# A change to a kernel

A Trainium2 kernel in raw Bass. Each change is traced through the code before it is run; then its result is given, and at the end why.

## The inputs

From the reference program:

~~~python
kernel_name = 'mk_adj_preln_d4_adj_r2_7f1a68'
~~~

The reference program's inputs, by name, type and shape:

~~~text
x: float32 [128, 64, 128]
adj: float32 [64, 64]
L0_gnn_W1: float32 [256, 128]
L0_gnn_b1: float32 [256]
L0_gnn_g1: float32 [256]
L0_gnn_be1: float32 [256]
L0_gnn_W2: float32 [128, 256]
L0_gnn_b2: float32 [128]
L0_gnn_g2: float32 [128]
L0_gnn_be2: float32 [128]
L1_gnn_Wg0: float32 [128, 128]
L1_gnn_bg0: float32 [128]
L1_gnn_Wg1: float32 [128, 128]
L1_gnn_bg1: float32 [128]
L1_gnn_Wih: float32 [4, 512, 128]
L1_gnn_Whh: float32 [4, 512, 128]
L1_gnn_bih: float32 [4, 512]
L1_gnn_bhh: float32 [4, 512]
L2_gnn_w1_loop: float32 [128, 128]
L2_gnn_w1_neigh: float32 [128, 128]
L2_gnn_b1: float32 [128]
L2_gnn_w2_loop: float32 [128, 128]
L2_gnn_w2_neigh: float32 [128, 128]
L2_gnn_b2: float32 [128]
L3_gnn_W: float32 [128, 128]
L3_gnn_a: float32 [256, 1]
~~~

## The kernel

This version passes the check below. Parts that the changes do not touch are left out, as marked.

~~~python
from contextlib import ExitStack
import concourse.bass as bass
from concourse import mybir
NB, T, D = 128, 64, 128
P = 128
TOK = NB * T
TILES = TOK // P
GT = 4
GC = GT * P
GB = GC // T
NG = TOK // GC
HALVES = 2
PASSES = 4
GATE_I, GATE_F, GATE_G, GATE_O = range(4)
EPS = 1e-5
# ... lines 16 to 21 left out
AX_X = mybir.AxisListType.X
(M_W1A, M_W1B, M_W2A, M_W2B, M_WG0, M_WG1, M_L1, M_N1, M_L2, M_N2, M_W3, M_W3T, M_EYE) = range(13)
N_MATS = 13
V_B1, V_G1, V_BE1, V_B2, V_G2, V_BE2, V_C1, V_A1, V_A2, V_BIH = 0, 2, 4, 6, 7, 8, 9, 10, 11, 12
V_BHH = V_BIH + 4 * PASSES
N_VECS = V_BHH + 4 * PASSES
R_BG0, R_BG1, R_C2 = range(3)
N_ROWS = 3
UNIT_W = {1: 8, 2: 8, 3: 7, 4: 8}
UNITS = {p: (T // p) // UNIT_W[p] for p in UNIT_W}
UC = 8 * NB
def past(eng, semaphore, value):
    if isinstance(value, int) and value <= 0:
        return
    eng.wait_ge(semaphore, value)
def each_group(eng, stages, unroll=2):
    depth = max(lag for lag, _ in stages)
    first = depth + 2
    turns = (NG - first) // unroll
    for t in range(first):
        for lag, stage in stages:
            if 0 <= t - lag < NG:
                stage(t - lag, (t - lag) % unroll)
    if turns > 0:
        with eng.Fori(0, turns) as turn:
            for t in range(first, first + unroll):
                for lag, stage in stages:
                    stage(turn * unroll + (t - lag), (t - lag) % unroll)
    for t in range(first + unroll * max(turns, 0), NG + depth):
        for lag, stage in stages:
            if 0 <= t - lag < NG:
                stage(t - lag, (t - lag) % unroll)
def build(nc, x_d, adj_d, adjt_d, mats_d, lstm_d, vecs_d, rows_d, out_d):
    ctx = ExitStack()
    with ctx:
        def sb(name, shape, dt=F32, scope=ctx):
            return scope.enter_context(nc.sbuf_tensor(name, shape, dt))
        def sem(name):
            return ctx.enter_context(nc.semaphore(name))
        X = sb("X", [P, TOK])
        mats = sb("mats", [P, N_MATS, P])
        vecs = sb("vecs", [P, N_VECS])
        rows = sb("rows", [P, N_ROWS, P])
        A = sb("A", [P, P])
        AT = sb("AT", [P, P])
        AhatT = sb("AhatT", [P, P])
        An = sb("An", [P, P])
        Dinv = sb("Dinv", [P, P])
        bg0_agg = sb("bg0_agg", [P, P])
        c2_half = sb("c2_half", [P, P])
        s2_rep = sb("s2_rep", [P, P])
        mask_bf = sb("mask_bf", [P, P], BF16)
        eye_bf = sb("eye_bf", [P, P], BF16)
# ... lines 75 to 87 stand in the diff
            Y1 = sb("Y1", [P, HALVES, TOK], scope=zone)
# ... lines 89 to 98 stand in the diff
            wh = sb("wh", [P, 4, GC], scope=zone)
        gates = sb("gates", [P, 5, UC])
        cell = sb("cell", [P, 3, UC])
        s_hi = sb("s_hi", [P, 3, UC], F32R)
        s_lo = sb("s_lo", [P, 3, UC], F32R)
        PS = ctx.enter_context(nc.psum_tensor("PS", [P, 8, GC], F32))
        def group(buf, g):
            return buf[:, bass.ds(g * GC, GC)]
        def tiles(ap):
            return ap.rearrange("p (i c) -> p i c", i=GT)
        def per_tile(buf, g):
            return buf[:, bass.ds(g * GT, GT)].unsqueeze(2).broadcast_to([P, GT, P])
        def repeated(ap, n):
            return ap.unsqueeze(1).broadcast_to([P, n, ap.shape[1]])
        def tile(ap, i):
            return ap[:, i * P:(i + 1) * P]
        names = {}
        def s(name):
            if name not in names:
# ... lines 118 to 143 stand in the diff
                sp.dma_start(group(out_d, g), group(X, g)).then_inc(x_out, 16)
            sp.wait_ge(x_out, 16 * NG)
        def lstm_cols(h, p, j, u, w0, w):
            v = h[:, 0:(T // p) * p, :].rearrange("q (w p) b -> q w p b", p=p)
            return v[:, bass.ds(u * UNIT_W[p] + w0, w), j, :]
        def lstm_order(eng, step):
            step(1, 0, 0, 0, 0, 0)
            with eng.Fori(1, UNITS[1]) as u:
# ... lines 152 to 158 left out
            with eng.Fori(1, UNITS[2] // 2) as pair:
# ... lines 160 to 162 left out
            for p in (3, 4):
                for j in range(p):
                    with eng.Fori(0, UNITS[p]) as u:
# ... lines 166 to 170 left out
        def slot(gate):
            return PS[:, 2 * gate:2 * gate + 2, :].rearrange("p k c -> p (k c)")
        def two(stage):
            return lambda g, q: stage(g, q % 2)
        def staging(ph):
# ... lines 176 to 232 stand in the diff
                if j > 0:
                    pool.wait_ge(s("f_done"), nf + 1)
                    nc.gpsimd.tensor_tensor(c, c, gates[:, GATE_F, 0:w * NB], ALU.mult).then_inc(s("fc_done"), 1)
                pool.wait_ge(s("hi_done"), n + 1)
                full = gates[:, GATE_O, 0:w * NB]
                if j == p - 1:
                    out, hi = lstm_cols(h_lo, p, j, u, 0, w), lstm_cols(h_hi, p, j, u, 0, w)
                    full = full.rearrange("q (w b) -> q w b", b=NB)
                else:
                    out, hi = s_lo[:, su, 0:w * NB], s_hi[:, su, 0:w * NB]
# ... lines 243 to 267 stand in the diff
                nc.scalar.copy(dst, PS[:, bank, :]).then_inc(done, 1)
            def l0_hidden(g, par):
                act.wait_ge(s("l0_w"), g + 1)
                for m in range(HALVES):
                    last = nc.scalar.activation(Y1[:, m, bass.ds(g * GC, GC)], PS[:, 2 + 2 * m + par, :], ACT.Identity,
                                                bias=vecs[:, V_B1 + m:V_B1 + m + 1])
                last.then_inc(s("l0_y"), 1)
            each_group(act, [
                (0, lambda g, par: evacuate(g, par, par, st[:, 2, par, :], s("l0_agg"), s("l0_w"), s("l0_e"))),
                (1, l0_hidden)])
            act.wait_ge(s("bn1_ready"), 1)
            def l0_act(g, par):
                past(act, s("l0b_w"), g - 1)
                for m in range(HALVES):
                    last = nc.scalar.activation(st[:, 4 + m, par, :], Y1[:, m, bass.ds(g * GC, GC)], ACT.Relu,
                                                bias=bn[:, m, 5:6], scale=bn[:, m, 4:5])
                last.then_inc(s("l0b_r"), 1)
            each_group(act, [(0, l0_act)])
# ... lines 286 to 295 stand in the diff
                nc.scalar.activation(st[:, 4, par, :], st[:, 3, par, :], ACT.Relu).then_inc(s("l1_r"), 1)
            def relu2(g, par):
                act.wait_ge(s("l1_agg2"), g + 1)
                src = PS[:, 6 + par, :].rearrange("p (b t) -> p b t", t=T)
# ... lines 300 to 308 stand in the diff
                for gate, name, func in ((GATE_G, "g", ACT.Tanh), (GATE_I, "i", ACT.Sigmoid),
                                         (GATE_F, "f", ACT.Sigmoid), (GATE_O, "o", ACT.Sigmoid)):
                    m = n
                    if gate == GATE_F:
# ... lines 313 to 316 left out
                    past(act, s({"g": "c_ready", "i": "c_ready", "f": "fc_done", "o": "h_ready"}[name]), m)
                    col = (p - 1) * 4 + gate
                    nc.scalar.activation(gates[:, gate, 0:w], slot(gate)[:, 0:w], func,
                                         bias=gate_bias[:, col:col + 1]).then_inc(s(name + "_done"), 1)
                act.wait_ge(s("c_ready"), n + 1)
# ... lines 322 to 339 stand in the diff
                for i in range(GT):
                    last = nc.scalar.activation(tile(st_more[:, 0, par, :], i), tile(st_again[:, 5, par, :], i), ACT.Exp,
                                                bias=small[:, par, 1, i:i + 1], accum_out=small[:, par, 2, i:i + 1])
                last.then_inc(s("l3_p"), 1)
            def values(g, q):
                act.wait_ge(s("l3_w"), g + 1)
# ... lines 346 to 361 stand in the diff
            dve.wait_ge(s("setup"), 1)
            nc.vector.reduce_sum(deg[:, 2:3], Dinv[:], AX_X).then_inc(s("setup"), 1)
            nc.vector.scalar_tensor_tensor(deg[:, 3:4], deg[:, 0:1], 1.0, deg[:, 1:2], ALU.add, ALU.add)
# ... lines 365 to 370 stand in the diff
            nc.vector.tensor_tensor(gate_bias[:], vecs[:, V_BIH:V_BHH], vecs[:, V_BHH:N_VECS], ALU.add)
            dve.wait_ge(s("dinv_ready"), 1)
            nc.vector.tensor_scalar(Dinv[:], eye, deg[:, 5:6], None, ALU.mult).then_inc(s("dinv_diag"), 1)
            dve.wait_ge(s("setup_mm"), 3)
            nc.vector.tensor_scalar(AhatT[:], PS[:, 0, 0:P], deg[:, 5:6], None, ALU.mult).then_inc(s("ahat_ready"), 1)
            nc.vector.tensor_copy(bg0_agg[:], PS[:, 1, 0:P])
# ... lines 377 to 400 stand in the diff
                nc.vector.tensor_tensor(bn[:, k, 4:5], bn[:, k, 3:4], vecs[:, gamma:gamma + 1],
                                        ALU.mult).then_inc(s("bn_chain"), 1)
                dve.wait_ge(s("bn_chain"), 2 * k + 1)
# ... lines 404 to 410 stand in the diff
            for m in range(HALVES):
                batch_norm(m, V_G1 + m, V_BE1 + m, "bn1")
            dve.wait_ge(s("bn1_rstd"), 1)
# ... lines 414 to 420 stand in the diff
                                        ALU.add).then_inc(s("l0b_y"), 1)
            def out_stats(g, par):
                dve.wait_ge(s("l0b_y"), g + 1)
                nc.vector.bn_stats(ystats[:, 2, bass.ds(g, 1), :], group(Y2, g)).then_inc(s("l0b_st"), 1)
            each_group(dve, [(0, out_bias), (1, out_stats)])
            dve.wait_ge(s("l0b_st"), NG)
            nc.vector.bn_aggr(bn[:, 2, 0:2], ystats[:, 2, :, :]).then_inc(s("bn_aggr"), 1)
            dve.wait_ge(s("bn_aggr"), 3)
# ... lines 429 to 454 stand in the diff
                past(dve, s("l1_agg2"), g - 1)
                nc.vector.tensor_tensor(tiles(st[:, 5, par, :]), tiles(PS[:, 4 + par, :]),
                                        repeated(rows[:, R_BG1, :], GT), ALU.add).then_inc(s("l1_u"), 1)
            def low_part(g, par):
                dve.wait_ge(s("l1_hi"), g + 1)
                src = PS[:, 6 + par, :].rearrange("p (b t) -> p b t", t=T)
                hi, lo = (h[:, :, bass.ds(g * GB, GB)].rearrange("p t b -> p b t") for h in (h_hi, h_lo))
# ... lines 462 to 469 stand in the diff
                gi, gg, go, tc = (gates[:, k, 0:w * NB] for k in (GATE_I, GATE_G, GATE_O, 4))
                c = cell[:, su, 0:w * NB]
                dve.wait_ge(s("g_done"), n + 1)
                dve.wait_ge(s("i_done"), n + 1)
                if j == 0:
                    nc.vector.tensor_tensor(c, gi, gg, ALU.mult).then_inc(s("c_ready"), 1)
                else:
                    nc.vector.tensor_tensor(gi, gi, gg, ALU.mult).then_inc(s("ig_done"), 1)
                    dve.wait_ge(s("ig_done"), nf + 1)
                    dve.wait_ge(s("fc_done"), nf + 1)
                    nc.vector.tensor_tensor(c, c, gi, ALU.add).then_inc(s("c_ready"), 1)
                dve.wait_ge(s("o_done"), n + 1)
                dve.wait_ge(s("tc_done"), n + 1)
                nc.vector.tensor_tensor(go, go, tc, ALU.mult).then_inc(s("hf_done"), 1)
                dve.wait_ge(s("hf_done"), n + 1)
                if j == p - 1:
                    nc.vector.tensor_copy(lstm_cols(h_hi, p, j, u, 0, w),
                                          go.rearrange("q (w b) -> q w b", b=NB)).then_inc(s("hi_done"), 1)
                else:
# ... lines 489 to 498 stand in the diff
                                               ALU.add).then_inc(s("l2_half"), 1)
            def conv2_bias(g, par):
                dve.wait_ge(s("l2_c2"), g + 1)
                nc.vector.scalar_tensor_tensor(tiles(st_more[:, 0, par, :]), tiles(PS[:, 6 + par, :]), 0.5,
                                               repeated(c2_half[:], GT), ALU.mult, ALU.add).then_inc(s("l2_v"), 1)
            def conv2_out(g, par):
                dve.wait_ge(s("l2_v"), g + 1)
                dve.wait_ge(s("l2_half"), g + 1)
# ... lines 507 to 517 stand in the diff
                dve.wait_ge(s("l3_s1"), g + 1)
# ... lines 519 to 533 stand in the diff
                past(dve, s("l3_pn"), g - 1)
                nc.vector.reciprocal(small[:, par, 3, :], small[:, par, 2, :]).then_inc(s("l3_rinv"), 1)
            def result(g, par):
                dve.wait_ge(s("l3_att"), g + 1)
# ... lines 538 to 544 stand in the diff
            def per_token_tile(bank, data, rhs, first=True):
                for i in range(GT):
                    last = mm(tile(PS[:, bank, :], i), tile(data, i), rhs, start=first and i == 0, stop=i == GT - 1,
                              skip_group_check=True)
                return last
            def turned(bank, data):
                for i in range(GT):
                    last = nc.tensor.transpose(tile(PS[:, bank, :], i), tile(data, i), eye)
                return last
            pe.wait_ge(mats_in, 16)
            pe.wait_ge(vecs_in, 32)
            pe.wait_ge(adj_in, 64)
            mm(PS[:, 1, 0:P], rows[:, R_BG0, :], AT[:], start=True, stop=True).then_inc(s("setup_mm"), 1)
            mm(PS[:, 2, 0:2], mats[:, M_W3T, :], vecs[:, V_A1:V_A2 + 1], start=True, stop=True).then_inc(s("setup_mm"), 1)
            pe.wait_ge(s("dinv_diag"), 1)
            mm(PS[:, 0, 0:P], An[:], Dinv[:], start=True, stop=True).then_inc(s("setup_mm"), 1)
            pe.wait_ge(s("setup_ps"), 2)
            pe.wait_ge(s("ahat_ready"), 1)
            def l0_aggregate(g, par):
                pe.wait_ge(s("l0_h"), g + 1)
                past(pe, s("l0_e"), g - 1)
                per_token_tile(par, st[:, 1, par, :], AhatT[:]).then_inc(s("l0_agg"), 1)
            def l0_hidden(g, par):
                pe.wait_ge(s("l0_e"), g + 1)
                past(pe, s("l0_y"), g - 1)
                for m in range(HALVES):
                    last = mm(PS[:, 2 + 2 * m + par, :], mats[:, M_W1A + m, :], st[:, 2, par, :], start=True, stop=True)
                last.then_inc(s("l0_w"), 1)
            each_group(pe, [(0, l0_aggregate), (1, l0_hidden)])
            def l0_out(g, par):
                pe.wait_ge(s("l0b_r"), g + 1)
                past(pe, s("l0b_y"), g - 1)
                for m in range(HALVES):
                    last = mm(PS[:, 6 + par, :], mats[:, M_W2A + m, :], st[:, 4 + m, par, :], start=m == 0,
# ... lines 579 to 600 stand in the diff
                per_token_tile(4 + par, st[:, 4, par, :], mats[:, M_WG1, :]).then_inc(s("l1_w1"), 1)
            def l1_agg2(g, par):
# ... lines 603 to 609 stand in the diff
                w = UNIT_W[p]
                if p == 2 and j == 0:
                    pe.wait_ge(s("h_ready"), u * 2 + 2)
# ... lines 613 to 618 left out
                for gate, name in ((GATE_G, "g"), (GATE_I, "i"), (GATE_F, "f"), (GATE_O, "o")):
                    if gate == GATE_F and j == 0:
                        continue
                    past(pe, s(name + "_done"), nf if gate == GATE_F else n)
                    parts = ((w_hi, 0), (w_hi, 1), (w_lo, 0))
                    for w0 in range(0, w, 4):
# ... lines 625 to 629 left out
                                      for wt, k in parts]
                        for k, (lhs, rhs) in enumerate(terms):
                            last = mm(out, lhs, rhs, start=k == 0, stop=k == len(terms) - 1)
# ... lines 633 to 644 stand in the diff
                per_token_tile(2, st_again[:, 2, par, :], mats[:, M_N1, :]).then_inc(s("l2_n1"), 1)
            def l2_c1(g, par):
                pe.wait_ge(s("l2_n1e"), g + 1)
                past(pe, s("l2_r"), g - 1)
                mm(PS[:, 4 + par, :], mats[:, M_L1, :], st_again[:, 2, par, :], start=True, stop=False,
                   skip_group_check=True)
                per_token_tile(4 + par, st_again[:, 3, par, :], AT[:], first=False).then_inc(s("l2_c1"), 1)
            def l2_n2(g, par):
                pe.wait_ge(s("l2_r"), g + 1)
                past(pe, s("l2_n2e"), g)
                per_token_tile(3, st_again[:, 4, par, :], mats[:, M_N2, :]).then_inc(s("l2_n2"), 1)
            def l2_c2(g, par):
                pe.wait_ge(s("l2_n2e"), g + 1)
                past(pe, s("l2_v"), g - 1)
# ... lines 659 to 666 stand in the diff
                turned(0, st_again[:, 1, par, :]).then_inc(s("l3_t"), 1)
            def l3_products(g, par):
                pe.wait_ge(s("l3_e"), g + 1)
                past(pe, s("l3_we"), g)
                per_token_tile(1, st_again[:, 2, par, :], mats[:, M_W3, :]).then_inc(s("l3_w"), 1)
                past(pe, s("l3_z"), g)
                mm(PS[:, 3 + par, :], s2_rep[:], st_again[:, 2, par, :], start=True, stop=False, skip_group_check=True)
                mm(tiles(PS[:, 3 + par, :]), eye_bf[:], repeated(mask_bf[:], GT), start=False, stop=True,
                   skip_group_check=True)
                for i in range(GT):
                    last = mm(PS[:, 2, i:i + 1], tile(st_again[:, 2, par, :], i), Wa[:, 0:1], start=i == 0,
                              stop=i == GT - 1, skip_group_check=True)
                last.then_inc(s("l3_s"), 1)
            def l3_turn_probs(g, par):
                pe.wait_ge(s("l3_pn"), g + 1)
                past(pe, s("l3_pt"), g)
                turned(5, st_more[:, 1, par, :]).then_inc(s("l3_t2"), 1)
            def l3_attend(g, q):
                par = q % 2
                pe.wait_ge(s("l3_pt"), g + 1)
                pe.wait_ge(s("l3_we"), g + 1)
                past(pe, s("l3_x"), g - 1)
                for i in range(GT):
# ... lines 690 to 696 stand in the diff
    from concourse.bass_utils import run_bass_kernel_spmd
    a = {k: np.asarray(v) for k, v in inputs.items()}
    def square(m):
        return m.reshape(P, -1)
    w2t = a["L0_gnn_W2"].T
    mats = np.stack([
        a["L0_gnn_W1"].T[:, 0:P], a["L0_gnn_W1"].T[:, P:2 * P], w2t[0:P], w2t[P:2 * P],
        a["L1_gnn_Wg0"], a["L1_gnn_Wg1"], a["L2_gnn_w1_loop"], a["L2_gnn_w1_neigh"], a["L2_gnn_w2_loop"],
        a["L2_gnn_w2_neigh"], a["L3_gnn_W"], a["L3_gnn_W"].T, np.eye(P, dtype=np.float32)], axis=1)
    lstm = np.stack([a["L1_gnn_Wih"], a["L1_gnn_Whh"]], axis=1).reshape(PASSES, 2, 4, P, P)
    lstm = lstm.transpose(4, 0, 1, 2, 3).reshape(P, PASSES, 8, P)
    columns = [a["L0_gnn_b1"], a["L0_gnn_g1"], a["L0_gnn_be1"], a["L0_gnn_b2"], a["L0_gnn_g2"], a["L0_gnn_be2"],
               a["L2_gnn_b1"], a["L3_gnn_a"], a["L1_gnn_bih"], a["L1_gnn_bhh"]]
    vecs = np.concatenate([c.reshape(-1, P) for c in columns], axis=0).T
    rows = np.stack([a["L1_gnn_bg0"], a["L1_gnn_bg1"], a["L2_gnn_b2"]])
    x = a["x"].reshape(TILES, P, D).transpose(1, 0, 2).reshape(P, TOK)
    arrays = {"x": x, "adj": a["adj"], "adjt": a["adj"].T, "mats": mats, "lstm": lstm, "vecs": vecs, "rows": rows}
# ... lines 714 to 716 left out
    out = nc.dram_tensor("out", (P, TOK), F32, kind="ExternalOutput").ap()
# ... lines 718 to 720 left out
    return np.ascontiguousarray(y.reshape(P, TILES, D).transpose(1, 0, 2).reshape(NB, T, D))
~~~

## The check

Each version is built for the chip and then run in the instruction-level simulator with its race detector on. The run must end, and the outputs must be finite and agree with the reference within bounds. A version can fail by a data race, a semaphore race, a deadlock, NaN or inf, wrong values, a read of memory that it has not written, or a refusal by the build. The simulator fills memory that was never written with NaN and refuses most reads of bytes that still belong to an earlier tile.

## Change 1, to the kernel above

~~~diff
--- before.py
+++ after.py
@@ -75,13 +75,14 @@
         Wa = sb("Wa", [P, 2])
         gate_bias = sb("gate_bias", [P, 4 * PASSES])
         deg = sb("deg", [P, 8])
-        half_neg = sb("half_neg", [P, TILES])
-        stats = sb("stats", [P, TILES, 6])
-        ln = sb("ln", [P, 8, TILES])
-        mean, rstd = ln[:, 0, :], ln[:, 1, :]
+        half_neg = sb("half_neg", [P, GT])
+        mean = sb("mean", [P, TILES])
+        rstd = sb("rstd", [P, TILES])
+        tstats = sb("tstats", [P, 2, GT, 6])
+        lnv = sb("lnv", [P, 2, 6, GT])
         ystats = sb("ystats", [P, HALVES + 1, NG, 6])
         bn = sb("bn", [P, HALVES + 1, 8])
-        small = sb("small", [P, 2, 4, GT])
+        small = sb("small", [P, 2, 5, GT])
         w_hi = sb("w_hi", [P, PASSES, 8, P], F32R)
         w_lo = sb("w_lo", [P, PASSES, 8, P], F32R)
         with ExitStack() as zone:
@@ -89,10 +90,10 @@
         h_hi = sb("h_hi", [P, T, NB], F32R)
         h_lo = sb("h_lo", [P, T, NB], F32R)
         with ExitStack() as zone:
-            st = st_0 = sb("st", [P, 6, 2, GC], scope=zone)
+            st = st_0 = sb("st", [P, 7, 2, GC], scope=zone)
             with ExitStack() as inner:
-                raw_w = sb("raw_w", [P, PASSES, 8, P], scope=inner)
-            Y2 = sb("Y2", [P, TOK], scope=zone)
+                Y2 = sb("Y2", [P, TOK], scope=inner)
+            raw_w = sb("raw_w", [P, PASSES, 8, P], scope=zone)
         with ExitStack() as zone:
             st_again = sb("st_again", [P, 6, 2, GC], scope=zone)
             st_more = sb("st_more", [P, 3, 2, GC], scope=zone)
@@ -118,26 +119,22 @@
                 names[name] = sem(name)
             return names[name]
         mats_in, vecs_in, adj_in, lstm_in = (s(n) for n in ("mats_in", "vecs_in", "adj_in", "lstm_in"))
-        X_PARTS = 4
-        x_in = [s(f"x_in{n}") for n in range(X_PARTS)]
+        eye_in = s("eye_in")
+        XQ = 4
+        x_in = [s(f"x_in{q}") for q in range(XQ)]
         x_out = s("x_out")
         zeroed = s("zeroed")
         eye = mats[:, M_EYE, :]
         block = ctx.enter_context(nc.Block())
         @block.sync
         def _(sp):
-            part = TOK // X_PARTS
-            sp.dma_start(X[:, 0:part], x_d[:, 0:part]).then_inc(x_in[0], 16)
-            sp.dma_start(mats[:], mats_d).then_inc(mats_in, 16)
-            sp.dma_start(vecs[:], vecs_d).then_inc(vecs_in, 16)
-            sp.dma_start(rows[:], rows_d.unsqueeze(0).broadcast_to([P, N_ROWS, P])).then_inc(vecs_in, 16)
-            sp.wait_ge(zeroed, 2)
-            for b in range(2):
-                q = slice(b * T, (b + 1) * T)
-                sp.dma_start(A[q, q], adj_d).then_inc(adj_in, 16)
-                sp.dma_start(AT[q, q], adjt_d).then_inc(adj_in, 16)
-            for n in range(1, X_PARTS):
-                sp.dma_start(X[:, n * part:(n + 1) * part], x_d[:, n * part:(n + 1) * part]).then_inc(x_in[n], 16)
+            for q in range(XQ):
+                sp.dma_start(group(X, q), group(x_d, q)).then_inc(x_in[q], 16)
+            with sp.Fori(1, NG // XQ) as turn:
+                for q in range(XQ):
+                    sp.wait_ge(x_in[q], turn * 16)
+                    sp.dma_start(group(X, turn * XQ + q), group(x_d, turn * XQ + q)).then_inc(x_in[q], 16)
+            sp.wait_ge(s("l0c_z"), NG)
             sp.dma_start(raw_w[:], lstm_d).then_inc(lstm_in, 16)
             with sp.Fori(0, NG) as g:
                 sp.wait_ge(s("l3_x"), g + 1)
@@ -176,57 +173,64 @@
             return st_0 if ph in ("l0", "l1") else st_again
         def centre(pool, ph, g, par):
             st = staging(ph)
+            pool.wait_ge(s(ph + "_var"), g + 1)
             past(pool, s(ph + "_h"), g - 1)
             nc.gpsimd.tensor_tensor(tiles(st[:, 0, par, :]), tiles(group(X, g)), per_tile(mean, g),
                                     ALU.subtract).then_inc(s(ph + "_d"), 1)
         def normalise(dve, ph, g, par, used):
             st = staging(ph)
             dve.wait_ge(s(ph + "_d"), g + 1)
+            dve.wait_ge(s(ph + "_rstd"), g + 1)
             past(dve, used, g - 1)
             nc.vector.scalar_tensor_tensor(tiles(st[:, 1, par, :]), tiles(st[:, 0, par, :]), 0.0, per_tile(rstd, g),
                                            ALU.max, ALU.mult).then_inc(s(ph + "_h"), 1)
-        def token_stats(dve, g, done):
+        def token_stats(dve, ph, g, par):
             for i in range(GT):
-                last = nc.vector.bn_stats(stats[:, bass.ds(g * GT + i, 1), :], X[:, bass.ds((g * GT + i) * P, P)])
-            last.then_inc(done, 1)
-        def ln_params(dve, ph):
-            chain = s(ph + "_chain")
-            me, ve, mo, vo = (stats[:, :, k] for k in (1, 2, 4, 5))
-            two_mean, dm, q, vs, va = (ln[:, k, :] for k in (2, 3, 4, 5, 6))
+                last = nc.vector.bn_stats(tstats[:, par, i, :], X[:, bass.ds((g * GT + i) * P, P)])
+            last.then_inc(s(ph + "_st"), 1)
+            me, ve, mo, vo = (tstats[:, par, :, k] for k in (1, 2, 4, 5))
+            two_mean, dm, vs, q, ve128, var = (lnv[:, par, k, :] for k in range(6))
+            dve.wait_ge(s(ph + "_st"), g + 1)
             nc.vector.tensor_tensor(two_mean, me, mo, ALU.add)
             nc.vector.tensor_tensor(dm, me, mo, ALU.subtract)
-            nc.vector.tensor_tensor(vs, ve, vo, ALU.add).then_inc(chain, 1)
-            dve.wait_ge(chain, 1)
-            nc.vector.tensor_scalar(mean, two_mean, 0.5, None, ALU.mult)
+            nc.vector.tensor_tensor(vs, ve, vo, ALU.add).then_inc(s(ph + "_sums"), 1)
+            dve.wait_ge(s(ph + "_sums"), g + 1)
+            nc.vector.tensor_scalar(mean[:, bass.ds(g * GT, GT)], two_mean, 0.5, None, ALU.mult)
             nc.vector.tensor_tensor(q, dm, dm, ALU.mult)
-            nc.vector.tensor_scalar(vs, vs, 1.0 / D, EPS, ALU.mult, ALU.add).then_inc(chain, 1)
-            dve.wait_ge(chain, 2)
-            nc.vector.scalar_tensor_tensor(va, q, 0.25, vs, ALU.mult, ALU.add).then_inc(s(ph + "_var"), 1)
-        def inverse_root(pool, ph):
-            pool.wait_ge(s(ph + "_var"), 1)
-            nc.gpsimd.tensor_tensor(rstd, ln[:, 6, :], half_neg[:], ALU.pow).then_inc(s(ph + "_rstd"), 1)
-            pool.wait_ge(s(ph + "_rstd"), 1)
+            nc.vector.tensor_scalar(ve128, vs, 1.0 / D, EPS, ALU.mult, ALU.add).then_inc(s(ph + "_parts"), 1)
+            dve.wait_ge(s(ph + "_parts"), g + 1)
+            past(dve, s(ph + "_rstd"), g - 1)
+            nc.vector.scalar_tensor_tensor(var, q, 0.25, ve128, ALU.mult, ALU.add).then_inc(s(ph + "_var"), 1)
+        def inverse_root(pool, ph, g, par):
+            pool.wait_ge(s(ph + "_var"), g + 1)
+            nc.gpsimd.tensor_tensor(rstd[:, bass.ds(g * GT, GT)], lnv[:, par, 5, :], half_neg[:],
+                                    ALU.pow).then_inc(s(ph + "_rstd"), 1)
         @block.gpsimd
         def _(pool):
-            pool.memset(half_neg[:], -0.5)
             pool.memset(A[:], 0.0).then_inc(zeroed, 1)
             pool.memset(AT[:], 0.0).then_inc(zeroed, 1)
+            pool.memset(half_neg[:], -0.5).then_inc(s("exponent_ready"), 1)
+            pool.wait_ge(s("exponent_ready"), 1)
             pool.wait_ge(s("deg_ready"), 1)
             nc.gpsimd.tensor_tensor(deg[:, 5:6], deg[:, 4:5], half_neg[:, 0:1], ALU.pow).then_inc(s("dinv_ready"), 1)
-            inverse_root(pool, "l0")
-            each_group(pool, [(0, lambda g, par: centre(pool, "l0", g, par))])
-            pool.wait_ge(s("w_hi_ready"), PASSES)
-            for p in range(PASSES):
-                nc.gpsimd.tensor_tensor(w_lo[:, p], raw_w[:, p], w_hi[:, p].bitcast(F32),
-                                        ALU.subtract).then_inc(s("w_lo_ready"), 1)
+            def norm_stages(ph):
+                return (lambda g, par: inverse_root(pool, ph, g, par)), (lambda g, par: centre(pool, ph, g, par))
+            root, less_mean = norm_stages("l0")
+            each_group(pool, [(0, root), (0, less_mean)])
             pool.wait_ge(s("bn1_var"), 2)
             for m in range(HALVES):
                 last = nc.gpsimd.tensor_tensor(bn[:, m, 3:4], bn[:, m, 2:3], half_neg[:, 0:1], ALU.pow)
             last.then_inc(s("bn1_rstd"), 1)
             pool.wait_ge(s("bn2_var"), 1)
             nc.gpsimd.tensor_tensor(bn[:, 2, 3:4], bn[:, 2, 2:3], half_neg[:, 0:1], ALU.pow).then_inc(s("bn2_rstd"), 1)
-            inverse_root(pool, "l1")
-            each_group(pool, [(0, lambda g, par: centre(pool, "l1", g, par))])
+            root, less_mean = norm_stages("l1")
+            each_group(pool, [(0, root), (0, less_mean)])
+            pool.wait_ge(lstm_in, 16)
+            for p in range(PASSES):
+                nc.gpsimd.tensor_copy(w_hi[:, p], raw_w[:, p]).then_inc(s("w_hi_ready"), 1)
+                pool.wait_ge(s("w_hi_ready"), p + 1)
+                nc.gpsimd.tensor_tensor(w_lo[:, p], raw_w[:, p], w_hi[:, p].bitcast(F32),
+                                        ALU.subtract).then_inc(s("w_lo_ready"), 1)
             def lstm_step(p, j, u, su, n, nf):
                 w = UNIT_W[p]
                 c = cell[:, su, 0:w * NB]
@@ -243,25 +247,34 @@
                 nc.gpsimd.tensor_tensor(out, full, hi.bitcast(F32), ALU.subtract).then_inc(s("h_ready"), 1)
             lstm_order(pool, lstm_step)
             def gather(g, par):
-                past(pool, s("l1c_t"), g - 1)
-                dst = st_again[:, 2, par, :].rearrange("p (b t) -> p b t", t=T)
+                past(pool, s("l1b_t"), g - 1)
+                dst = st_more[:, 1, par, :].rearrange("p (b t) -> p b t", t=T)
                 src_hi, src_lo = (h[:, :, bass.ds(g * GB, GB)].rearrange("p t b -> p b t").bitcast(F32)
                                   for h in (h_hi, h_lo))
-                nc.gpsimd.tensor_tensor(dst, src_hi, src_lo, ALU.add).then_inc(s("l1c_z"), 1)
+                nc.gpsimd.tensor_tensor(dst, src_hi, src_lo, ALU.add).then_inc(s("l1b_z"), 1)
             pool.wait_ge(s("h_ready"), lstm_steps())
-            each_group(pool, [(0, gather)])
-            inverse_root(pool, "l2")
-            each_group(pool, [(0, lambda g, par: centre(pool, "l2", g, par))])
-            inverse_root(pool, "l3")
+            root, less_mean = norm_stages("l2")
+            next_root, less_next_mean = norm_stages("l3")
+            each_group(pool, [(0, gather), (1, root), (1, less_mean), (5, next_root)])
             def divide(g, par):
                 pool.wait_ge(s("l3_rinv"), g + 1)
                 past(pool, s("l3_t2"), g - 1)
                 r = small[:, par, 3, :].unsqueeze(2).broadcast_to([P, GT, P])
                 nc.gpsimd.tensor_tensor(tiles(st_more[:, 1, par, :]), tiles(st_more[:, 0, par, :]), r,
                                         ALU.mult).then_inc(s("l3_pn"), 1)
-            each_group(pool, [(0, two(lambda g, par: centre(pool, "l3", g, par))), (3, two(divide))], unroll=4)
+            each_group(pool, [(0, two(less_next_mean)), (2, two(divide))], unroll=4)
         @block.scalar
         def _(act):
+            act.preload_act_table_set("sigmoid_and_others")
+            act.dma_start(mats[:, M_EYE, :], mats_d[:, M_EYE, :]).then_inc(eye_in, 16)
+            act.wait_ge(zeroed, 2)
+            for b in range(2):
+                q = slice(b * T, (b + 1) * T)
+                act.dma_start(A[q, q], adj_d).then_inc(adj_in, 16)
+                act.dma_start(AT[q, q], adjt_d).then_inc(adj_in, 16)
+            act.dma_start(vecs[:], vecs_d).then_inc(vecs_in, 16)
+            act.dma_start(rows[:], rows_d.unsqueeze(0).broadcast_to([P, N_ROWS, P])).then_inc(vecs_in, 16)
+            act.dma_start(mats[:, 0:M_EYE, :], mats_d[:, 0:M_EYE, :]).then_inc(mats_in, 16)
             def evacuate(g, par, bank, dst, ready, used, done, need=None):
                 act.wait_ge(ready, g + 1)
                 past(act, used, g - 1)
@@ -286,10 +299,8 @@
             act.wait_ge(s("bn2_ready"), 1)
             def l0_affine(g, par):
                 past(act, s("l0c_t"), g - 1)
-                nc.scalar.activation(st[:, 2, par, :], group(Y2, g), ACT.Identity,
+                nc.scalar.activation(st[:, 6, par, :], group(Y2, g), ACT.Identity,
                                      bias=bn[:, 2, 5:6], scale=bn[:, 2, 4:5]).then_inc(s("l0c_z"), 1)
-            each_group(act, [(0, l0_affine)])
-            act.wait_ge(s("l0c_st"), NG)
             def relu1(g, par):
                 act.wait_ge(s("l1_v"), g + 1)
                 past(act, s("l1_w1"), g - 1)
@@ -300,9 +311,10 @@
                 dst = h_hi[:, :, bass.ds(g * GB, GB)].rearrange("p t b -> p b t")
                 nc.scalar.activation(dst, src, ACT.Relu).then_inc(s("l1_hi"), 1)
             each_group(act, [
-                (0, lambda g, par: evacuate(g, par, par, st[:, 2, par, :], s("l1_agg"), s("l1_w0"), s("l1_e"))),
-                (1, relu1),
-                (3, relu2)])
+                (5, relu1),
+                (7, relu2),
+                (0, l0_affine),
+                (3, lambda g, par: evacuate(g, par, 2, st[:, 2, par, :], s("l1_agg"), s("l1_w0"), s("l1_e")))])
             act.wait_ge(s("l1_lo"), NG)
             def lstm_step(p, j, u, su, n, nf):
                 w = UNIT_W[p] * NB
@@ -322,18 +334,17 @@
                 past(act, s("hf_done"), n)
                 nc.scalar.activation(gates[:, 4, 0:w], cell[:, su, 0:w], ACT.Tanh).then_inc(s("tc_done"), 1)
             lstm_order(act, lstm_step)
-            act.wait_ge(s("l1c_st"), NG)
             def conv1_out(g, par):
                 act.wait_ge(s("l2_c1"), g + 1)
                 past(act, s("l2_c2"), g - 1)
                 nc.scalar.activation(st_again[:, 4, par, :], PS[:, 4 + par, :], ACT.Relu,
                                      bias=vecs[:, V_C1:V_C1 + 1]).then_inc(s("l2_r"), 1)
             each_group(act, [
-                (0, lambda g, par: evacuate(g, par, par, st_again[:, 2, par, :], s("l2_t"), s("l2_c1"), s("l2_e"))),
-                (1, lambda g, par: evacuate(g, par, 2, st_again[:, 3, par, :], s("l2_n1"), s("l2_c1"), s("l2_n1e"))),
-                (2, conv1_out),
-                (3, lambda g, par: evacuate(g, par, 3, st_again[:, 5, par, :], s("l2_n2"), s("l2_c2"), s("l2_n2e")))])
-            act.wait_ge(s("l2_st"), NG)
+                (1, conv1_out),
+                (0, lambda g, par: evacuate(g, par, 1, st_again[:, 2, par, :], s("l2_t"), s("l2_c1"), s("l2_e"))),
+                (0, lambda g, par: evacuate(g, par, 2, st_again[:, 3, par, :], s("l2_n1"), s("l2_c1"), s("l2_n1e"))),
+                (1, lambda g, par: evacuate(g, par, 3, st_again[:, 5, par, :], s("l2_n2"), s("l2_c2"), s("l2_n2e")))])
+            act.wait_ge(s("l3_st"), NG)
             def exponent(g, par):
                 act.wait_ge(s("l3_m"), g + 1)
                 past(act, s("l3_pn"), g - 1)
@@ -346,16 +357,15 @@
                 past(act, s("l3_att"), g - 3)
                 nc.scalar.copy(wh[:, q, :], PS[:, 1, :]).then_inc(s("l3_we"), 1)
             each_group(act, [
+                (1, values),
                 (0, two(lambda g, par: evacuate(g, par, 0, st_again[:, 2, par, :], s("l3_t"), s("l3_s"), s("l3_e")))),
-                (1, values),
-                (2, two(exponent)),
                 (3, two(lambda g, par: evacuate(g, par, 5, st_more[:, 2, par, :], s("l3_t2"), s("l3_att"),
-                                                s("l3_pt"))))], unroll=4)
+                                                s("l3_pt")))),
+                (1, two(exponent))], unroll=4)
         @block.vector
         def _(dve):
-            dve.wait_ge(mats_in, 16)
+            dve.wait_ge(eye_in, 16)
             dve.wait_ge(adj_in, 64)
-            dve.wait_ge(vecs_in, 32)
             nc.vector.reduce_sum(deg[:, 0:1], A[:], AX_X)
             nc.vector.reduce_sum(deg[:, 1:2], AT[:], AX_X)
             nc.vector.tensor_tensor(Dinv[:], A[:], eye, ALU.mult).then_inc(s("setup"), 1)
@@ -365,6 +375,7 @@
             nc.vector.tensor_tensor(An[:], A[:], eye, ALU.add).then_inc(s("setup"), 1)
             dve.wait_ge(s("setup"), 3)
             nc.vector.tensor_tensor(deg[:, 4:5], deg[:, 3:4], deg[:, 2:3], ALU.subtract).then_inc(s("deg_ready"), 1)
+            dve.wait_ge(vecs_in, 32)
             nc.vector.tensor_copy(eye_bf[:], eye)
             nc.vector.tensor_scalar(mask_bf[:], A[:], 0.0, MASKED, ALU.is_equal, ALU.mult)
             nc.vector.tensor_scalar(c2_half[:], rows[:, R_C2, :], 0.5, None, ALU.mult)
@@ -377,24 +388,18 @@
             nc.vector.tensor_copy(Wa[:], PS[:, 2, 0:2]).then_inc(s("setup_ps"), 1)
             dve.wait_ge(s("setup_ps"), 1)
             nc.vector.tensor_copy(s2_rep[:], Wa[:, 1:2].broadcast_to([P, P])).then_inc(s("setup_ps"), 1)
-            for n in range(X_PARTS):
-                dve.wait_ge(x_in[n], 16)
-                with dve.Fori(n * NG // X_PARTS, (n + 1) * NG // X_PARTS) as g:
-                    token_stats(dve, g, s("l0_st0"))
-            dve.wait_ge(s("l0_st0"), NG)
-            ln_params(dve, "l0")
-            dve.wait_ge(s("l0_rstd"), 1)
+            def first_stats(g, q):
+                dve.wait_ge(x_in[q], (g - q) * (16 // XQ) + 16)
+                token_stats(dve, "l0", g, q % 2)
             def hidden_stats(g, par):
                 dve.wait_ge(s("l0_y"), g + 1)
                 for m in range(HALVES):
                     last = nc.vector.bn_stats(ystats[:, m, bass.ds(g, 1), :], Y1[:, m, bass.ds(g * GC, GC)])
-                last.then_inc(s("l0_st"), 1)
+                last.then_inc(s("l0_hst"), 1)
             each_group(dve, [
-                (0, lambda g, par: normalise(dve, "l0", g, par, s("l0_agg"))),
-                (3, hidden_stats)])
-            dve.wait_ge(lstm_in, 16)
-            for p in range(PASSES):
-                nc.vector.tensor_copy(w_hi[:, p], raw_w[:, p]).then_inc(s("w_hi_ready"), 1)
+                (0, first_stats),
+                (1, two(lambda g, par: normalise(dve, "l0", g, par, s("l0_agg")))),
+                (4, two(hidden_stats))], unroll=XQ)
             def batch_norm(k, gamma, beta, name):
                 nc.vector.tensor_scalar(bn[:, k, 2:3], bn[:, k, 1:2], EPS, None, ALU.add).then_inc(s(name + "_var"), 1)
             def batch_norm_end(k, gamma, beta, done):
@@ -404,7 +409,7 @@
                 nc.vector.tensor_tensor(bn[:, k, 6:7], bn[:, k, 0:1], bn[:, k, 4:5], ALU.mult).then_inc(s("bn_chain"), 1)
                 dve.wait_ge(s("bn_chain"), 2 * k + 2)
                 return nc.vector.tensor_tensor(bn[:, k, 5:6], vecs[:, beta:beta + 1], bn[:, k, 6:7], ALU.subtract)
-            dve.wait_ge(s("l0_st"), NG)
+            dve.wait_ge(s("l0_hst"), NG)
             for m in range(HALVES):
                 nc.vector.bn_aggr(bn[:, m, 0:2], ystats[:, m, :, :]).then_inc(s("bn_aggr"), 1)
             dve.wait_ge(s("bn_aggr"), 2)
@@ -414,7 +419,6 @@
             for m in range(HALVES):
                 last = batch_norm_end(m, V_G1 + m, V_BE1 + m, "bn1")
             last.then_inc(s("bn1_ready"), 1)
-            dve.wait_ge(s("w_lo_ready"), PASSES)
             def out_bias(g, par):
                 dve.wait_ge(s("l0b_w"), g + 1)
                 nc.vector.tensor_scalar(group(Y2, g), PS[:, 6 + par, :], vecs[:, V_B2:V_B2 + 1], None,
@@ -429,26 +433,22 @@
             batch_norm(2, V_G2, V_BE2, "bn2")
             dve.wait_ge(s("bn2_rstd"), 1)
             batch_norm_end(2, V_G2, V_BE2, "bn2").then_inc(s("bn2_ready"), 1)
-            def residual(ph, bank):
+            def residual(ph, bank, banks=2):
                 def stage(g, par):
                     dve.wait_ge(s(ph + "_t"), g + 1)
-                    nc.vector.tensor_tensor(group(X, g), PS[:, bank + par, :], group(X, g),
+                    nc.vector.tensor_tensor(group(X, g), PS[:, bank + par % banks, :], group(X, g),
                                             ALU.add).then_inc(s(ph + "_x"), 1)
                 return stage
-            def stats_stage(ph):
+            def stats_stage(ph, next_ph):
                 def stage(g, par):
                     dve.wait_ge(s(ph + "_x"), g + 1)
-                    token_stats(dve, g, s(ph + "_st"))
+                    token_stats(dve, next_ph, g, par)
                 return stage
-            each_group(dve, [(0, residual("l0c", 0)), (1, stats_stage("l0c"))])
-            dve.wait_ge(s("l0c_st"), NG)
-            ln_params(dve, "l1")
-            dve.wait_ge(s("l1_rstd"), 1)
             def add_bg0(g, par):
                 dve.wait_ge(s("l1_w0"), g + 1)
                 past(dve, s("l1_r"), g - 1)
                 nc.vector.tensor_tensor(st[:, 3, par, :].rearrange("p (r c) -> p r c", c=P),
-                                        PS[:, 2 + par, :].rearrange("p (r c) -> p r c", c=P),
+                                        PS[:, 3, :].rearrange("p (r c) -> p r c", c=P),
                                         repeated(bg0_agg[:], GT), ALU.add).then_inc(s("l1_v"), 1)
             def add_bg1(g, par):
                 dve.wait_ge(s("l1_w1"), g + 1)
@@ -462,8 +462,8 @@
                 nc.vector.scalar_tensor_tensor(lo, src, 0.0, hi.bitcast(F32), ALU.max,
                                                ALU.subtract).then_inc(s("l1_lo"), 1)
             each_group(dve, [
-                (0, lambda g, par: normalise(dve, "l1", g, par, s("l1_agg"))),
-                (1, add_bg0), (2, add_bg1), (3, low_part)])
+                (6, low_part), (0, residual("l0c", 0)), (3, add_bg0), (0, stats_stage("l0c", "l1")), (4, add_bg1),
+                (1, lambda g, par: normalise(dve, "l1", g, par, s("l1_agg")))])
             dve.wait_ge(s("l1_lo"), NG)
             def lstm_step(p, j, u, su, n, nf):
                 w = UNIT_W[p]
@@ -489,10 +489,6 @@
                     nc.vector.tensor_copy(s_hi[:, su, 0:w * NB], go).then_inc(s("hi_done"), 1)
             lstm_order(dve, lstm_step)
             dve.wait_ge(s("h_ready"), lstm_steps())
-            each_group(dve, [(0, residual("l1c", 0)), (1, stats_stage("l1c"))])
-            dve.wait_ge(s("l1c_st"), NG)
-            ln_params(dve, "l2")
-            dve.wait_ge(s("l2_rstd"), 1)
             def add_half_input(g, par):
                 dve.wait_ge(s("l2_h"), g + 1)
                 nc.vector.scalar_tensor_tensor(group(X, g), st_again[:, 1, par, :], 0.5, group(X, g), ALU.mult,
@@ -507,11 +503,10 @@
                 nc.vector.scalar_tensor_tensor(group(X, g), st_more[:, 0, par, :], 0.0, group(X, g), ALU.max,
                                                ALU.add).then_inc(s("l2_x"), 1)
             each_group(dve, [
-                (0, lambda g, par: normalise(dve, "l2", g, par, s("l2_t"))),
-                (0, add_half_input), (4, conv2_bias), (4, conv2_out), (5, stats_stage("l2"))])
-            dve.wait_ge(s("l2_st"), NG)
-            ln_params(dve, "l3")
-            dve.wait_ge(s("l3_rstd"), 1)
+                (2, add_half_input), (0, residual("l1b", 0, 1)), (5, conv2_out), (5, stats_stage("l2", "l3")),
+                (1, lambda g, par: normalise(dve, "l2", g, par, s("l2_t"))),
+                (0, stats_stage("l1b", "l2")), (4, conv2_bias)])
+            dve.wait_ge(s("l3_st"), NG)
             def scores(g, par):
                 dve.wait_ge(s("l3_s"), g + 1)
                 nc.vector.tensor_copy(small[:, par, 0, :], PS[:, 2, 0:GT]).then_inc(s("l3_s1"), 1)
@@ -519,15 +514,16 @@
                 s1 = small[:, par, 0, :].unsqueeze(2).broadcast_to([P, GT, P])
                 nc.vector.tensor_tensor(tiles(st_again[:, 4, par, :]), tiles(PS[:, 3 + par, :]), s1,
                                         ALU.add).then_inc(s("l3_z"), 1)
+            def row_max(g, par):
                 dve.wait_ge(s("l3_z"), g + 1)
                 past(dve, s("l3_p"), g - 1)
                 nc.vector.scalar_tensor_tensor(st_again[:, 5, par, :], st_again[:, 4, par, :], 0.2,
                                                st_again[:, 4, par, :], ALU.mult, ALU.max).then_inc(s("l3_l"), 1)
                 dve.wait_ge(s("l3_l"), g + 1)
-                nc.vector.tensor_reduce(small[:, par, 0, :], tiles(st_again[:, 5, par, :]), AX_X,
+                nc.vector.tensor_reduce(small[:, par, 4, :], tiles(st_again[:, 5, par, :]), AX_X,
                                         ALU.max).then_inc(s("l3_mx"), 1)
                 dve.wait_ge(s("l3_mx"), g + 1)
-                nc.vector.tensor_scalar(small[:, par, 1, :], small[:, par, 0, :], -1.0, None,
+                nc.vector.tensor_scalar(small[:, par, 1, :], small[:, par, 4, :], -1.0, None,
                                         ALU.mult).then_inc(s("l3_m"), 1)
             def inverse_sum(g, par):
                 dve.wait_ge(s("l3_p"), g + 1)
@@ -538,7 +534,7 @@
                 nc.vector.tensor_tensor(group(X, g), PS[:, 6 + par, :], group(X, g), ALU.add).then_inc(s("l3_x"), 1)
             each_group(dve, [
                 (0, two(lambda g, par: normalise(dve, "l3", g, par, s("l3_t")))),
-                (1, two(scores)), (2, two(inverse_sum)), (4, two(result))], unroll=4)
+                (1, two(scores)), (2, two(inverse_sum)), (1, two(row_max)), (4, two(result))], unroll=4)
         @block.tensor
         def _(pe):
             mm = nc.tensor.matmul
@@ -579,22 +575,20 @@
                               stop=m == HALVES - 1)
                 last.then_inc(s("l0b_w"), 1)
             each_group(pe, [(0, l0_out)])
-            def back(ph, buf):
+            def back(ph, buf, banks):
                 def stage(g, par):
                     pe.wait_ge(s(ph + "_z"), g + 1)
-                    past(pe, s(ph + "_x"), g - 1)
-                    turned(par, buf[:, 2, par, :]).then_inc(s(ph + "_t"), 1)
+                    past(pe, s(ph + "_x"), g + 1 - banks)
+                    turned(par % banks, buf[:, par, :]).then_inc(s(ph + "_t"), 1)
                 return stage
-            each_group(pe, [(0, back("l0c", st))])
-            pe.wait_ge(s("l0c_st"), NG)
             def l1_agg(g, par):
                 pe.wait_ge(s("l1_h"), g + 1)
-                past(pe, s("l1_e"), g - 1)
-                per_token_tile(par, st[:, 1, par, :], AT[:]).then_inc(s("l1_agg"), 1)
+                past(pe, s("l1_e"), g)
+                per_token_tile(2, st[:, 1, par, :], AT[:]).then_inc(s("l1_agg"), 1)
             def l1_w0(g, par):
                 pe.wait_ge(s("l1_e"), g + 1)
-                past(pe, s("l1_v"), g - 1)
-                mm(PS[:, 2 + par, :], mats[:, M_WG0, :], st[:, 2, par, :], start=True, stop=True).then_inc(s("l1_w0"), 1)
+                past(pe, s("l1_v"), g)
+                mm(PS[:, 3, :], mats[:, M_WG0, :], st[:, 2, par, :], start=True, stop=True).then_inc(s("l1_w0"), 1)
             def l1_w1(g, par):
                 pe.wait_ge(s("l1_r"), g + 1)
                 past(pe, s("l1_u"), g - 1)
@@ -603,7 +597,7 @@
                 pe.wait_ge(s("l1_u"), g + 1)
                 past(pe, s("l1_lo"), g - 1)
                 per_token_tile(6 + par, st[:, 5, par, :], AT[:]).then_inc(s("l1_agg2"), 1)
-            each_group(pe, [(0, l1_agg), (1, l1_w0), (2, l1_w1), (3, l1_agg2)])
+            each_group(pe, [(4, l1_w0), (5, l1_w1), (3, l1_agg), (0, back("l0c", st[:, 6], 2)), (6, l1_agg2)])
             pe.wait_ge(s("w_lo_ready"), PASSES)
             pe.wait_ge(s("l1_lo"), NG)
             def lstm_step(p, j, u, su, n, nf):
@@ -633,12 +627,10 @@
                     last.then_inc(s(name + "_mm"), 1)
             lstm_order(pe, lstm_step)
             pe.wait_ge(s("tc_done"), lstm_steps())
-            each_group(pe, [(0, back("l1c", st_again))])
-            pe.wait_ge(s("l1c_st"), NG)
             def l2_turn(g, par):
                 pe.wait_ge(s("l2_h"), g + 1)
-                past(pe, s("l2_e"), g - 1)
-                turned(par, st_again[:, 1, par, :]).then_inc(s("l2_t"), 1)
+                past(pe, s("l2_e"), g)
+                turned(1, st_again[:, 1, par, :]).then_inc(s("l2_t"), 1)
             def l2_n1(g, par):
                 pe.wait_ge(s("l2_e"), g + 1)
                 past(pe, s("l2_n1e"), g)
@@ -659,8 +651,8 @@
                 per_token_tile(6 + par, st_again[:, 4, par, :], mats[:, M_L2, :])
                 mm(PS[:, 6 + par, :], AT[:], st_again[:, 5, par, :], start=False, stop=True,
                    skip_group_check=True).then_inc(s("l2_c2"), 1)
-            each_group(pe, [(0, l2_turn), (1, l2_n1), (2, l2_c1), (3, l2_n2), (4, l2_c2)])
-            pe.wait_ge(s("l2_st"), NG)
+            each_group(pe, [(0, back("l1b", st_more[:, 1], 1)), (2, l2_n1), (3, l2_n2), (2, l2_c1), (1, l2_turn), (3, l2_c2)])
+            pe.wait_ge(s("l3_st"), NG)
             def l3_turn(g, par):
                 pe.wait_ge(s("l3_h"), g + 1)
                 past(pe, s("l3_e"), g)
@@ -690,7 +682,7 @@
                     last = mm(tile(PS[:, 6 + par, :], i), tile(st_more[:, 2, par, :], i),
                               tile(wh[:, q, :], i), start=i == 0, stop=i == GT - 1, skip_group_check=True)
                 last.then_inc(s("l3_att"), 1)
-            each_group(pe, [(0, two(l3_turn)), (1, two(l3_products)), (3, two(l3_turn_probs)), (4, l3_attend)], unroll=4)
+            each_group(pe, [(1, two(l3_products)), (0, two(l3_turn)), (4, l3_attend), (3, two(l3_turn_probs))], unroll=4)
 def kernel(**inputs):
     import numpy as np
     import concourse.bacc as bacc
~~~

### Trace

**Step 1. Hunks in diff order.**
- Buffers: `half_neg` shrinks to GT columns. `mean` and `rstd` become their own tensors. `tstats` and `lnv` have two parity slots. `small` gets row 4. `st` gets row 6.
- `Y2` is now the inner buffer, and `raw_w` takes its place afterwards.
- SP: X arrives in 16 groups over `x_in[0..3]`. `raw_w` loads after `l0c_z`. The small loads move to ACT, with `eye_in` new.
- Helpers: `centre`, `normalise`, `token_stats` and `inverse_root` work per group, with semaphores `_st`, `_sums`, `_parts`, `_var`, `_rstd`.
- Pool: per-group roots, weight split after l1, `gather` into `st_more[1]`, and `next_root` at lag 5.
- ACT: `l0_affine` writes `st[6]` and merges with l1. The l2 and l3 lists are reordered.
- DVE: stats and residual stages merge into the l0, l1 and l2 loops. `row_max` is split off, using `small[4]`.
- PE: `back` merges with l1 (banks 0, 1) and l2 (bank 0). `l1_agg` uses bank 2, `l1_w0` bank 3, `l2_turn` bank 1.

**Step 2. Space.** The three zones and the `gates` family start at the same place after `h_lo`, because each zone is released.
- Fixed part through `w_lo`: 32768 (X) + 6656 + 176 + 1536 + 4096 + 512 + 8 + 64 + 32 + 16 + 512 + 192 + 192 + 1152 + 96 + 160 + 32768 = 80936 bytes.
- `h_hi` and `h_lo`, or `Y1`: 65536, giving 146472.
- Zone: `st` 28672 + `Y2` 32768 = 61440, giving 207912. The gates family needs 57344.
- About 4,900 bytes remain, so it fits.

**Step 3. X loading.** NG is 16. The loop has turn 1 to 3 and waits `x_in[q] >= turn*16` before the next DMA on that semaphore, so one DMA is in flight per semaphore. `first_stats` waits `(g-q)*4+16`: g=0 gives 16, g=6 with q=2 gives 32, g=15 with q=3 gives 64. All match.

**Step 4. Setup.** DVE reads A, AT and eye after `adj_in` 64 and `eye_in` 16. It reads `vecs` and `rows` after `vecs_in` 32. PE waits `mats_in` 16, which now covers matrices 0 to 11. `half_neg` is waited through `exponent_ready`. ACT waits `zeroed` 2 before the four block loads. Pool memsets wait for nothing, so no cycle forms.

**Step 5. Does `raw_w` land on live bytes?** It covers zone bytes 28672 to 45056, inside old `Y2`. SP waits `l0c_z >= 16`, the last read of `Y2`; DVE's readers precede `bn2_ready`. Later `cell` and `s_hi` overlay `raw_w`, but PE waits `w_lo_ready` 4 before any LSTM product. `gather` writes `st_more[1]` at 28672, over `cell` slot 2, after all `h_ready`, which follow `tc_done`. These are ordered.

**Step 6. l0 parity slots.** At group g, `var` is written after `past(dve, s(ph + "_rstd"), g - 1)`, so Pool has finished reading g-2. `mean` precedes `var` on DVE, and `centre` waits `_var`. `normalise` waits `_rstd`. Only one phase uses the slots here.

**Step 7. l1 loop, trip t.** DVE `add_bg0(t-3)` needs PE `l1_w0(t-3)`, first in PE trip t+1. That needs `l1_e(t-3)` from ACT trip t and `l1_v(t-4)` from DVE trip t-1. `low_part(t-6)` needs ACT trip t+1, which needs PE trip t's `l1_agg2(t-6)`; its `l1_u(t-6)` is from DVE trip t-2. No cycle. Single bank 2 is freed by `past(pe, s("l1_e"), g)`, and bank 3 by `l1_v`.

**Step 8. l2 progress.** ACT's `evacuate` of `l2_n1(s)` needs PE trip s+2, whose `l2_n1` needs only `l2_e(s)`, issued earlier by ACT. `l2_n2(t-3)` needs `conv1_out(t-3)`, fed by `l2_c1(t-3)` in PE trip t-1. DVE `conv2_bias(t-4)` needs PE trip t-1. Pool `next_root(t-5)` needs DVE trip t. This runs to the end. Bank 0 is released by `l1b_x`, bank 1 by `l2_e`.

**Step 9. Can l2 and l3 share `lnv` in one loop?** Both stats stages use `lnv[:, par, ...]`, with lags 0 and 5, so opposite parity in one trip. DVE trip 5 runs in this order: `add_half_input(3)`, `residual(5)`, `conv2_out(0)`, l3 stats(0), `normalise(4)`, l2 stats(5), `conv2_bias(1)`.
- DVE trip 4 wrote l2's variance of group 4 to `lnv[0,5]`. Pool reads it in its trip 5: `gather(5)`, then `root(4)`.
- l3 stats(0) in DVE trip 5 also has par 0 and writes `var` to `lnv[0,5]`. Its guard is `past(dve, s("l3_rstd"), -1)`, which emits nothing and names the other phase.

**Step 10. Is there an indirect order from Pool `root(4)` to that write?** DVE's largest `l2_rstd` wait so far is 4, from `normalise(3)`, covering groups 0 to 3. The wait for 5 belongs to `normalise(4)`, after the write. `residual(5)` waits `l1b_t >= 6`, which PE gives after `l1b_z >= 6`, from `gather(5)`. Pool issues `gather(5)` before `root(4)`, so this proves nothing about the root. `conv2_out(0)` waits for old values. PE's `back(5)` is first in its trip and inherits at most `l2_h(3)`. No path exists.

**Step 11. Middle and last trips.** At t=10, l3 group 5 and l2 group 9 share parity 1, with guard `l3_rstd >= 4`, Pool's trip 8. Pool's `root(9)` is in trip 10. The same gap remains. At t=16, l3 group 11 meets l2 group 15, and no `residual` remains in that trip. If the write comes first, l2 group g would also get l3's variance. The reverse overlap closes: l2 stats(t) follows `normalise(t-1)`, whose `l2_rstd >= t` comes after Pool's `next_root(t-6)`.

**Step 12. l3 loop.** `row_max(t-1)` provides `l3_m` in DVE trip t, before `result(t-4)`. ACT `exponent(t-1)` needs it and `l3_pn(t-3)` from Pool trip t-1. `divide(t-2)` needs `inverse_sum(t-2)`, issued before `row_max`. `l3_attend(t-4)` needs `l3_pt(t-4)`, ACT trip t-1. No cycle. `small[4]` keeps the maximum apart from the scores.

**Step 13. Weighing.** Space, loading, overlays and loop progress hold. The remaining fault is Pool's read of `lnv[:, par, 5, :]` for l2 against DVE's l3 write of the same bytes, unordered from trip 5. Pool would usually read early, so values may come out right, but a detector working from waits should report it. The forecast is a data race.

Verdict before the run: it fails with a data race (chance of passing: 30 in 100).

### Result

The version failed with a data race.

~~~text
RaceCondition: Single-core race (core 0)
WRITE(lnv) without proper synchronization with prior op READ(lnv) which is Pool instruction #148, but this WRITE is only synchronized with Pool instructions through #147.
Prior Instruction I-540 :  PL TensorTensor wait:S[l2_var]>=5 out=[dt.float32@rstd_set+16:[[64, 128], [1, 4]]] in=[dt.float32@lnv_set+20:[[48, 128], [1, 4]], dt.float32@half_neg_set:[[4, 128], [1, 4]]] op=AluOpType.pow  update:S[l2_rstd]++1
Current Instruction I-3336 : DVE TensorScalarPtr wait:S[l3_parts]>=1 out=[dt.float32@lnv_set+20:[[48, 128], [1, 4]]] in=[dt.float32@lnv_set+12:[[48, 128], [1, 4]], 0.25, dt.float32@lnv_set+16:[[48, 128], [1, 4]]] op0=AluOpType.mult reverse0=False op1=AluOpType.add reverse1=False apply_transpose=False is_tensor_scalar_addr=False is_scalar_tensor_tensor=True is_tensor_tensor_scan=False negate_second_output=False  update:S[l3_var]++1
~~~

## Trying a fix

Steps 9 and 10 found it: I-540, Pool #148, is l2's `root(4)` reading `lnv[0,5]` (`l2_var` >= 5). I-3336, l3's group-0 `var` write (`l3_parts` >= 1), is ordered only through Pool #147. Separate l3 slots remove the sharing.

~~~diff
--- before.py
+++ after.py
@@ -80,5 +80,5 @@
         rstd = sb("rstd", [P, TILES])
         tstats = sb("tstats", [P, 2, GT, 6])
-        lnv = sb("lnv", [P, 2, 6, GT])
+        lnv = sb("lnv", [P, 4, 6, GT])
         ystats = sb("ystats", [P, HALVES + 1, NG, 6])
         bn = sb("bn", [P, HALVES + 1, 8])
@@ -190,5 +190,6 @@
             last.then_inc(s(ph + "_st"), 1)
             me, ve, mo, vo = (tstats[:, par, :, k] for k in (1, 2, 4, 5))
-            two_mean, dm, vs, q, ve128, var = (lnv[:, par, k, :] for k in range(6))
+            slot_ln = par + (2 if ph == "l3" else 0)
+            two_mean, dm, vs, q, ve128, var = (lnv[:, slot_ln, k, :] for k in range(6))
             dve.wait_ge(s(ph + "_st"), g + 1)
             nc.vector.tensor_tensor(two_mean, me, mo, ALU.add)
@@ -204,5 +205,6 @@
         def inverse_root(pool, ph, g, par):
             pool.wait_ge(s(ph + "_var"), g + 1)
-            nc.gpsimd.tensor_tensor(rstd[:, bass.ds(g * GT, GT)], lnv[:, par, 5, :], half_neg[:],
+            slot_ln = par + (2 if ph == "l3" else 0)
+            nc.gpsimd.tensor_tensor(rstd[:, bass.ds(g * GT, GT)], lnv[:, slot_ln, 5, :], half_neg[:],
                                     ALU.pow).then_inc(s(ph + "_rstd"), 1)
         @block.gpsimd
~~~

Phase l3 now writes and reads `lnv` slots 2 and 3, while l2 keeps 0 and 1, so each slot is guarded by its own phase's `_rstd`. The cost is 192 bytes per partition of the about 4,900 left, and no wait is added, so no cycle arises. `tstats` stays within DVE. The main risk is a fault later in the l2 or l3 loops that the first message hid. Chance of passing: 84 in 100.

The patched version passed the check.

The pass confirms that separate `lnv` slots cure the fault in the simulator; the patched version was not run on a chip. It adds no wait and keeps the overlap, giving up 192 bytes per partition. "each slot is guarded by its own phase's `_rstd`" is too wide: slots 0 and 1 also serve l0 and l1, and groups 0 and 1 get no guard, so the handovers rest on the waits in `normalise`.

## Why change 1 failed

The deciding rule comes from the Trainium skill's architecture overview: engines run in parallel, and only semaphores order them. A guard on one phase's count therefore says nothing by itself about another phase's reader that its engine issues after the counted instruction.

Before the change, `ln_params` ran once per phase, and `dve.wait_ge(s("l2_rstd"), 1)` stood ahead of the l2 loop. Pool had finished with l2's variances before DVE wrote any for l3.

A chip could be harmed too: a write that overtakes the read gives l2 group 4 the wrong `rstd`.

The trace in hindsight. The forecast was right. Steps 9 and 10 decided it: they named the exact pair, the skipped guard and the missing `l2_rstd` wait for 5.

Step 2 is false in "The three zones and the `gates` family start at the same place after `h_lo`": `Y1`'s zone opens before `h_hi`, and only the two later zones and `gates` start at the same place after `h_lo`. Its total of 207912 stands.

Step 8 is false in "needs only `l2_e(s)`": `l2_n1` also has `past(pe, s("l2_n1e"), g)`, and `back` stands ahead of it in the trip.

The patched version's pass settles the doubts on space, the `raw_w` overlay and loop progress for the simulator. Step 13's "usually read early" is a guess about timing.

To carry over. When per-phase loops are merged so that two phases overlap, check every scratch slot that both phases use: a reuse guard on one phase's semaphore does not by itself cover the other phase's reader that another engine issues after the counted instruction. Some chain of waits must order that reader before the write, or the phases need slots of their own.
